# A change to a kernel

A Trainium2 kernel in Tile for eight cores. Each change is traced through the code before it is run; then its result is given, and at the end why.

## The inputs

From the reference program:

~~~python
kernel_name = 'mk_hybrid_d1_jaxref_r8_871ede'
~~~

The reference program's inputs, by name, type and shape, before any split over the cores:

~~~text
L0_attn_a_x: bfloat16 [16, 512, 128]
L0_attn_a_W: bfloat16 [384, 128]
L0_attn_a_b: bfloat16 [384]
L0_attn_b_Wqkv: bfloat16 [384, 128]
L0_attn_b_bqkv: bfloat16 [384]
L0_attn_b_Wout: bfloat16 [128, 128]
L0_attn_b_bout: bfloat16 [128]
L0_attn_b_proj: bfloat16 [16, 8, 64]
L0_ffn_router: bfloat16 [128, 8]
L0_ffn_experts_gate: bfloat16 [8, 128, 64]
L0_ffn_experts_up: bfloat16 [8, 128, 64]
L0_ffn_experts_down: bfloat16 [8, 64, 128]
L0_ffn_shared_gate: bfloat16 [128, 128]
L0_ffn_shared_up: bfloat16 [128, 128]
L0_ffn_shared_down: bfloat16 [128, 128]
~~~

## The kernel

This version passes the check below.

~~~python
from concourse import bass, mybir
F32 = mybir.dt.float32
BF16 = mybir.dt.bfloat16
AF = mybir.ActivationFunctionType
ALU = mybir.AluOpType
AX = mybir.AxisListType
EPS = 1e-5
DELTA = 1e-6
def input_shard_spec():
    return {"L0_attn_a_x": (("core_a", "core_b", "hbm"), None, None)}
class Net:
    def __init__(self, tc, ins, pools):
        self.tc, self.nc, self.ins = tc, tc.nc, {k: v[:] for k, v in ins.items()}
        self.const, self.work, self.small, self.big, self.sm = pools
    def setup(self):
        nc, ins, const = self.nc, self.ins, self.const
        self.xb = const.tile([128, 8, 128], BF16, name="xb")
        xr = ins["L0_attn_a_x"].flatten_outer_dims().rearrange("(n p) c -> p n c", p=128)
        for b in range(2):
            nc.sync.dma_start(out=self.xb[:, 4 * b : 4 * b + 4, :], in_=xr[:, 4 * b : 4 * b + 4, :])
        wa = const.tile([128, 3, 128], BF16, name="wa")
        nc.scalar.dma_start(out=wa[:], in_=ins["L0_attn_a_W"].rearrange("(n p) c -> p n c", p=128))
        ba = const.tile([128, 3], BF16, name="ba")
        nc.scalar.dma_start(out=ba[:], in_=ins["L0_attn_a_b"].rearrange("(n p) -> p n", p=128))
        wb = const.tile([128, 3, 128], BF16, name="wb")
        nc.scalar.dma_start(out=wb[:], in_=ins["L0_attn_b_Wqkv"].rearrange("(n p) c -> p n c", p=128))
        bb = const.tile([128, 3], BF16, name="bb")
        nc.scalar.dma_start(out=bb[:], in_=ins["L0_attn_b_bqkv"].rearrange("(n p) -> p n", p=128))
        self.router = const.tile([128, 8], BF16, name="router")
        nc.sync.dma_start(out=self.router[:], in_=ins["L0_ffn_router"])
        self.wg = const.tile([128, 8, 64], BF16, name="wg")
        nc.sync.dma_start(out=self.wg[:], in_=ins["L0_ffn_experts_gate"].rearrange("e h d -> h e d"))
        self.wu = const.tile([128, 8, 64], BF16, name="wu")
        nc.sync.dma_start(out=self.wu[:], in_=ins["L0_ffn_experts_up"].rearrange("e h d -> h e d"))
        wd0 = const.tile([128, 4, 128], BF16, name="wd0")
        nc.sync.dma_start(
            out=wd0[:], in_=ins["L0_ffn_experts_down"].flatten_outer_dims().rearrange("(n p) c -> p n c", p=128)
        )
        self.sg = const.tile([128, 128], BF16, name="sg")
        nc.sync.dma_start(out=self.sg[:], in_=ins["L0_ffn_shared_gate"])
        self.su = const.tile([128, 128], BF16, name="su")
        nc.sync.dma_start(out=self.su[:], in_=ins["L0_ffn_shared_up"])
        sd0 = const.tile([128, 128], BF16, name="sd0")
        nc.sync.dma_start(out=sd0[:], in_=ins["L0_ffn_shared_down"])
        wo = const.tile([128, 128], BF16, name="wo")
        nc.sync.dma_start(out=wo[:], in_=ins["L0_attn_b_Wout"])
        self.bout = const.tile([1, 128], BF16, name="bout")
        nc.sync.dma_start(out=self.bout[:], in_=ins["L0_attn_b_bout"].unsqueeze(0))
        pj = const.tile([128, 64], BF16, name="pj")
        nc.sync.dma_start(out=pj[:], in_=ins["L0_attn_b_proj"].flatten_outer_dims())
        self.ident = const.tile([128, 128], BF16, name="ident")
        nc.gpsimd.memset(self.ident[:], 0.0)
        nc.gpsimd.affine_select(
            out=self.ident[:], in_=self.ident[:], pattern=[[1, 128]], compare_op=ALU.not_equal,
            fill=1.0, base=0, channel_multiplier=-1,
        )
        self.mhalf = const.tile([128, 4], F32, name="mhalf")
        nc.gpsimd.memset(self.mhalf[:], -0.5)
        mask16 = const.tile([128, 16], F32, name="mask16")
        nc.gpsimd.memset(mask16[:], 1.0)
        nc.gpsimd.affine_select(
            out=mask16[:], in_=mask16[:], pattern=[[-8, 16]], compare_op=ALU.is_ge, fill=0.0, base=0, channel_multiplier=1
        )
        nc.gpsimd.affine_select(
            out=mask16[:], in_=mask16[:], pattern=[[8, 16]], compare_op=ALU.is_ge, fill=0.0, base=7, channel_multiplier=-1
        )
        self.maskm = const.tile([128, 4], F32, name="maskm")
        nc.vector.tensor_reduce(
            out=self.maskm[:], in_=mask16[:].rearrange("p (j m) -> p m j", m=4), axis=AX.X, op=ALU.add
        )
        self.tri = const.tile([128, 128], BF16, name="tri")
        nc.gpsimd.memset(self.tri[:], 1.0)
        nc.gpsimd.affine_select(
            out=self.tri[:], in_=self.tri[:], pattern=[[1, 128]], compare_op=ALU.is_ge, fill=0.0, base=0, channel_multiplier=-1
        )
        self.ones1 = const.tile([1, 128], BF16, name="ones1")
        nc.gpsimd.memset(self.ones1[:], 1.0)
        self.bd = const.tile([128, 2, 9], F32, name="bd")
        nc.gpsimd.memset(self.bd[:], 0.0)
        nc.gpsimd.memset(self.bd[0:64, 0, :], 1.0)
        nc.gpsimd.memset(self.bd[64:128, 1, :], 1.0)
        def aug(w, b, name):
            wm = const.tile([128, 3, 128], BF16, name=name)
            for n in range(3):
                nc.vector.tensor_scalar(
                    out=wm[:, n, 0:127], in0=w[:, n, 0:127], scalar1=w[:, n, 127:128], scalar2=None, op0=ALU.subtract
                )
            nc.vector.tensor_copy(out=wm[:, :, 127], in_=b[:])
            return wm
        wam = aug(wa, ba, "wam")
        wbm = aug(wb, bb, "wbm")
        pt = self.sm.tile([128, 512], BF16, name="pt", tag="sm")
        for n in range(3):
            nc.tensor.transpose(out=pt[:, n * 128 : (n + 1) * 128], in_=wam[:, n, :], identity=self.ident[:])
        nc.tensor.transpose(out=pt[:, 384:512], in_=wbm[:, 2, :], identity=self.ident[:])
        self.wT = const.tile([128, 4, 128], BF16, name="wT")
        nc.vector.tensor_copy(out=self.wT[:], in_=pt[:].rearrange("p (n c) -> p n c", n=4))
        self.wdn = const.tile([128, 4, 128], BF16, name="wdn")
        nc.gpsimd.tensor_scalar(out=self.wdn[:], in0=wd0[:], scalar1=0.5, scalar2=None, op0=ALU.mult)
        self.sdn = const.tile([128, 128], BF16, name="sdn")
        nc.gpsimd.tensor_scalar(out=self.sdn[:], in0=sd0[:], scalar1=0.5, scalar2=None, op0=ALU.mult)
        pt2 = self.sm.tile([128, 128], BF16, name="pt2", tag="sm")
        nc.tensor.transpose(out=pt2[:], in_=wo[:], identity=self.ident[:])
        self.woT = const.tile([128, 128], BF16, name="woT")
        nc.vector.tensor_copy(out=self.woT[:], in_=pt2[:])
        pbd = const.tile([128, 16, 64], BF16, name="pbd")
        nc.vector.tensor_tensor(
            out=pbd[:], in0=pj[:].unsqueeze(1).to_broadcast([128, 16, 64]),
            in1=mask16[:].unsqueeze(2).to_broadcast([128, 16, 64]), op=ALU.mult,
        )
        self.wqk = const.tile([128, 2, 1024], BF16, name="wqk")
        for n in range(2):
            pw = self.big.tile([128, 1024], F32, name="pw", tag="big")
            for hf in range(2):
                nc.tensor.matmul(
                    pw[:, hf * 512 : hf * 512 + 512], lhsT=wbm[:, n, :],
                    rhs=pbd[:, 8 * hf : 8 * hf + 8, :], start=True, stop=True,
                )
            nc.scalar.copy(out=self.wqk[:, n, :], in_=pw[:])
        self.cT, self.ci = [const.tile([128, 256], BF16, name=f"cT{n}") for n in range(3)], 0
        for t in self.cT:
            nc.gpsimd.memset(t[:], 0.0)
        self.sel = const.tile([128, 4, 128], BF16, name="sel")
        nc.gpsimd.memset(self.sel[:], 1.0)
        for base, cm, st in ((0, -64, 1), (63, 64, -1)):
            nc.gpsimd.affine_select(
                out=self.sel[:], in_=self.sel[:], pattern=[[128 * st, 4], [st, 128]], compare_op=ALU.is_ge, fill=0.0,
                base=base, channel_multiplier=cm,
            )
        self.x1 = const.tile([128, 8, 128], F32, name="x1")
        self.x2 = const.tile([128, 8, 128], F32, name="x2")
        self.x3 = const.tile([128, 8, 128], F32, name="x3")
        self.y = const.tile([128, 8, 128], BF16, name="y")
        self.va = [const.tile([128, 4, 16, 9], BF16, name=f"va{b}") for b in range(2)]
        for t in self.va:
            nc.gpsimd.memset(t[:, :, :, 8:9], 1.0)
        self.vb = [const.tile([128, 4, 16, 9], BF16, name=f"vb{b}") for b in range(2)]
        for t in self.vb:
            nc.gpsimd.memset(t[:, :, :, 8:9], 1.0)
        self.kT, self.qe, self.state = [None] * 2, [None] * 2, [None] * 2
    def ln(self, x, nb, augmented, tag):
        nc = self.nc
        st = self.small.tile([128, nb, 6], F32, name="st", tag="st" + tag)
        mv = self.small.tile([128, nb, 2], F32, name="mv", tag="mv" + tag)
        for b in range(nb):
            nc.vector.bn_stats(out=st[:, b, :], in_=x[:, b, :])
        for b in range(nb):
            nc.vector.bn_aggr(out=mv[:, b, :], in_=st[:, b, :])
        ve = self.small.tile([128, nb], F32, name="ve", tag="ve" + tag)
        nc.gpsimd.tensor_scalar(out=ve[:], in0=mv[:, :, 1], scalar1=EPS, scalar2=None, op0=ALU.add)
        rs = self.small.tile([128, nb], F32, name="rs", tag="rs" + tag)
        nc.gpsimd.tensor_tensor(out=rs[:], in0=ve[:], in1=self.mhalf[:, 0:nb], op=ALU.pow)
        nm = self.small.tile([128, nb], F32, name="nm", tag="nm" + tag)
        nc.vector.scalar_tensor_tensor(
            out=nm[:], in0=mv[:, :, 0], scalar=-1.0, in1=rs[:], op0=ALU.mult, op1=ALU.mult
        )
        xn = self.work.tile([128, nb, 128], BF16, name="xn", tag="xn" + tag)
        w = 127 if augmented else 128
        for b in range(nb):
            nc.gpsimd.tensor_scalar(
                out=xn[:, b, 0:w], in0=x[:, b, 0:w], scalar1=rs[:, b : b + 1], scalar2=nm[:, b : b + 1],
                op0=ALU.mult, op1=ALU.add,
            )
        if augmented:
            nc.gpsimd.memset(xn[:, :, 127:128], 1.0)
        pt = self.sm.tile([128, nb * 128], BF16, name="ptx", tag="sm")
        for b in range(nb):
            nc.tensor.transpose(out=pt[:, b * 128 : (b + 1) * 128], in_=xn[:, b, :], identity=self.ident[:])
        xt = self.work.tile([128, nb * 128], BF16, name="xt", tag="xt" + tag)
        nc.vector.tensor_copy(out=xt[:], in_=pt[:])
        return xt
    def qkv_a(self, b):
        nc = self.nc
        xt = self.ln(self.xb[:, 4 * b : 4 * b + 4, :], 4, True, "a")
        pq = self.sm.tile([128, 512], F32, name="pq", tag="sm")
        nc.tensor.matmul(pq[:], lhsT=self.wT[:, 0, :], rhs=xt[:], start=True, stop=True)
        qe = self.work.tile([128, 4, 512], BF16, name="qe", tag="qe")
        for m in range(4):
            if m % 2:
                nc.scalar.activation(out=qe[:, m, :], in_=pq[:], func=AF.Copy, scale=self.maskm[:, m : m + 1])
            else:
                nc.vector.tensor_scalar(
                    out=qe[:, m, :], in0=pq[:], scalar1=self.maskm[:, m : m + 1], scalar2=None, op0=ALU.mult
                )
        pk = self.sm.tile([128, 512], F32, name="pk", tag="sm")
        nc.tensor.matmul(pk[:], lhsT=self.wT[:, 1, :], rhs=xt[:], start=True, stop=True)
        kT = self.work.tile([128, 512], BF16, name="kT", tag="kT")
        nc.scalar.copy(out=kT[:], in_=pk[:])
        pv = self.sm.tile([128, 4, 16, 8], F32, name="pv", tag="sm")
        for j in range(4):
            nc.tensor.matmul(pv[:, j], lhsT=xt[:, j * 128 : j * 128 + 128], rhs=self.wT[:, 2, :], start=True, stop=True)
        nc.vector.tensor_copy(out=self.va[b][:, :, :, 0:8], in_=pv[:])
        self.qe[b], self.kT[b] = qe, kT
    def attn_a(self, b, i):
        nc = self.nc
        qe, kT, va = self.qe[b], self.kT[b], self.va[b]
        o = self.sm.tile([128, 16, 9], F32, name="o", tag="sm")
        for half in range(2):
            ps = []
            for j in range(i + 1):
                s = self.big.tile([128, 1024], F32, name="s", tag="big")
                for r in range(2):
                    p0 = 32 * (2 * half + r)
                    nc.tensor.matmul(
                        s[:, r * 512 : r * 512 + 512], lhsT=kT[p0 : p0 + 32, j * 128 : j * 128 + 128],
                        rhs=qe[p0 : p0 + 32, :, i * 128 : i * 128 + 128], start=True, stop=True,
                    )
                p = self.work.tile([128, 8, 128], BF16, name="p", tag="p", bufs=10)
                nc.scalar.activation(
                    out=p[:].rearrange("p h t -> p (h t)"), in_=s[:], func=AF.Exp, scale=8.0**-0.5
                )
                if j == i:
                    nc.gpsimd.affine_select(
                        out=p[:], in_=p[:], pattern=[[0, 8], [1, 128]], compare_op=ALU.is_ge, fill=0.0,
                        base=0, channel_multiplier=-1,
                    )
                ps.append(p)
            for hh in range(8):
                h = 8 * half + hh
                for j in range(i + 1):
                    nc.tensor.matmul(
                        o[:, h, :], lhsT=ps[j][:, hh, :], rhs=va[:, j, h, :], start=(j == 0), stop=(j == i)
                    )
        rec = self.small.tile([128, 16], F32, name="rec", tag="rec")
        nc.vector.reciprocal(out=rec[:], in_=o[:, :, 8])
        yt = self.work.tile([128, 16, 8], F32, name="yt", tag="yt")
        nc.vector.tensor_tensor(
            out=yt[:], in0=o[:, :, 0:8], in1=rec[:].unsqueeze(2).to_broadcast([128, 16, 8]), op=ALU.mult
        )
        n = 4 * b + i
        nc.gpsimd.tensor_tensor(
            out=self.x1[:, n, :], in0=yt[:].rearrange("p h d -> p (h d)"), in1=self.xb[:, n, :], op=ALU.add
        )
    def ffn(self, xi, xo, u):
        nc = self.nc
        xin = xi[:, 2 * u : 2 * u + 2, :]
        xt = self.ln(xin, 2, False, "f")
        lg = self.sm.tile([128, 2, 8], F32, name="lg", tag="sm")
        for b in range(2):
            nc.tensor.matmul(lg[:, b, :], lhsT=xt[:, b * 128 : b * 128 + 128], rhs=self.router[:], start=True, stop=True)
        mx = self.small.tile([128, 2, 8], F32, name="mx", tag="mx")
        for b in range(2):
            nc.vector.max(out=mx[:, b, :], in_=lg[:, b, :])
        d = self.small.tile([128, 2, 8], F32, name="d", tag="d")
        nc.vector.tensor_tensor(out=d[:], in0=lg[:], in1=mx[:, :, 0:1].to_broadcast([128, 2, 8]), op=ALU.subtract)
        mk = self.small.tile([128, 2, 8], F32, name="mk", tag="mk")
        nc.vector.tensor_tensor(out=mk[:], in0=lg[:], in1=mx[:, :, 1:2].to_broadcast([128, 2, 8]), op=ALU.is_ge)
        e = self.small.tile([128, 2, 8], F32, name="e", tag="e")
        nc.scalar.activation(out=e[:], in_=d[:], func=AF.Exp)
        sm = self.small.tile([128, 2], F32, name="sme", tag="sme")
        nc.vector.tensor_reduce(out=sm[:], in_=e[:], axis=AX.X, op=ALU.add)
        rs = self.small.tile([128, 2], F32, name="rse", tag="rse")
        nc.vector.reciprocal(out=rs[:], in_=sm[:])
        em = self.small.tile([128, 2, 8], F32, name="em", tag="em")
        nc.vector.tensor_tensor(out=em[:], in0=e[:], in1=mk[:], op=ALU.mult)
        cf = self.small.tile([128, 2, 8], BF16, name="cf", tag="cf")
        nc.vector.tensor_tensor(
            out=cf[:], in0=em[:], in1=rs[:].unsqueeze(2).to_broadcast([128, 2, 8]), op=ALU.mult
        )
        g = self.big.tile([128, 4, 256], F32, name="g", tag="big")
        for c in range(4):
            nc.tensor.matmul(g[:, c, :], lhsT=self.wg[:, 2 * c : 2 * c + 2, :], rhs=xt[:], start=True, stop=True)
        th = self.work.tile([128, 4, 256], BF16, name="th", tag="th")
        nc.scalar.activation(out=th[:], in_=g[:], func=AF.Tanh, scale=0.5)
        a = self.work.tile([128, 4, 256], BF16, name="a", tag="a")
        nc.vector.scalar_tensor_tensor(out=a[:], in0=th[:], scalar=1.0, in1=g[:], op0=ALU.add, op1=ALU.mult)
        up = self.big.tile([128, 4, 256], F32, name="up", tag="big")
        for c in range(4):
            nc.tensor.matmul(up[:, c, :], lhsT=self.wu[:, 2 * c : 2 * c + 2, :], rhs=xt[:], start=True, stop=True)
        a2 = self.work.tile([128, 4, 256], BF16, name="a2", tag="a2")
        nc.vector.tensor_tensor(out=a2[:], in0=a[:], in1=up[:], op=ALU.mult)
        cb = self.big.tile([128, 4, 256], F32, name="cb", tag="big")
        pc = self.sm.tile([8, 256], BF16, name="pc", tag="sm")
        for b in range(2):
            nc.tensor.transpose(out=pc[:, b * 128 : b * 128 + 128], in_=cf[:, b, :], identity=self.ident[:])
        ct = self.cT[self.ci % len(self.cT)]
        self.ci += 1
        nc.vector.tensor_copy(out=ct[0:8, :], in_=pc[:])
        for c in range(4):
            nc.tensor.matmul(cb[:, c, :], lhsT=self.sel[:, c, :], rhs=ct[:], start=True, stop=True)
        hr = self.work.tile([128, 4, 256], BF16, name="hr", tag="hr")
        nc.vector.tensor_tensor(out=hr[:], in0=a2[:], in1=cb[:], op=ALU.mult)
        gs = self.sm.tile([128, 2, 256], F32, name="gs", tag="sm")
        nc.tensor.matmul(gs[:, 0, :], lhsT=self.sg[:], rhs=xt[:], start=True, stop=True)
        nc.tensor.matmul(gs[:, 1, :], lhsT=self.su[:], rhs=xt[:], start=True, stop=True)
        ths = self.work.tile([128, 256], BF16, name="ths", tag="ths")
        nc.scalar.activation(out=ths[:], in_=gs[:, 0, :], func=AF.Tanh, scale=0.5)
        as_ = self.work.tile([128, 256], BF16, name="as_", tag="as_")
        nc.vector.scalar_tensor_tensor(out=as_[:], in0=ths[:], scalar=1.0, in1=gs[:, 0, :], op0=ALU.add, op1=ALU.mult)
        hs = self.work.tile([128, 256], BF16, name="hs", tag="hs")
        nc.vector.tensor_tensor(out=hs[:], in0=as_[:], in1=gs[:, 1, :], op=ALU.mult)
        po = self.sm.tile([128, 2, 128], F32, name="po", tag="sm")
        for b in range(2):
            t = slice(b * 128, b * 128 + 128)
            nc.tensor.matmul(po[:, b, :], lhsT=hs[:, t], rhs=self.sdn[:], start=True, stop=False)
            for c in range(4):
                nc.tensor.matmul(po[:, b, :], lhsT=hr[:, c, t], rhs=self.wdn[:, c, :], start=False, stop=(c == 3))
        nc.vector.tensor_tensor(out=xo[:, 2 * u : 2 * u + 2, :], in0=po[:], in1=xin, op=ALU.add)
    def attn_b(self, u):
        nc = self.nc
        b, half_seq = u // 2, u % 2
        xin = self.x2[:, 2 * u : 2 * u + 2, :]
        xt = self.ln(xin, 2, True, "b")
        vb = self.vb[b][:, 2 * half_seq : 2 * half_seq + 2]
        pv = self.sm.tile([128, 2, 16, 8], F32, name="pvb", tag="sm")
        for c in range(2):
            nc.tensor.matmul(pv[:, c], lhsT=xt[:, c * 128 : c * 128 + 128], rhs=self.wT[:, 3, :], start=True, stop=True)
        nc.scalar.copy(out=vb[:, :, :, 0:8], in_=pv[:])
        feats = []
        for n in range(2):
            f = self.work.tile([128, 8, 256], BF16, name=f"f{n}", tag=f"f{n}")
            for hf in range(2):
                pf = self.big.tile([128, 4, 256], F32, name="pf", tag="big")
                for c in range(4):
                    w0 = (4 * hf + c) * 128
                    nc.tensor.matmul(pf[:, c, :], lhsT=self.wqk[:, n, w0 : w0 + 128], rhs=xt[:], start=True, stop=True)
                nc.scalar.activation(out=f[:, 4 * hf : 4 * hf + 4, :], in_=pf[:], func=AF.Relu)
            feats.append(f)
        qf, kf = feats
        kt = self.work.tile([128, 2, 1024], BF16, name="kt", tag="kt")
        for c in range(2):
            pf = self.big.tile([128, 1024], F32, name="pkt", tag="big")
            for hf in range(2):
                nc.tensor.matmul(
                    pf[:, hf * 512 : hf * 512 + 512], lhsT=xt[:, c * 128 : c * 128 + 128],
                    rhs=self.wqk[:, 1, hf * 512 : hf * 512 + 512], start=True, stop=True,
                )
            nc.scalar.activation(out=kt[:, c, :], in_=pf[:], func=AF.Relu)
        pt = None
        cx = self.work.tile([128, 2, 16, 8], BF16, name="cx", tag="cx")
        for c in range(2):
            first = half_seq == 0 and c == 0
            last = half_seq == 1 and c == 1
            t = slice(c * 128, c * 128 + 128)
            aws = []
            for hf in range(2):
                pa = self.big.tile([128, 2, 4, 128], F32, name="pa", tag="big")
                for pr in range(4):
                    for par in range(2):
                        p0 = 64 * par
                        nc.tensor.matmul(
                            pa[:, par, pr, :], lhsT=kf[p0 : p0 + 64, 4 * hf + pr, t],
                            rhs=qf[p0 : p0 + 64, 4 * hf + pr, t], start=True, stop=True,
                        )
                aw = self.work.tile([128, 2, 4, 128], BF16, name="aw", tag="aw")
                nc.vector.tensor_tensor(
                    out=aw[:].rearrange("p a b t -> p (a b) t"), in0=pa[:].rearrange("p a b t -> p (a b) t"),
                    in1=self.tri[:].unsqueeze(1).to_broadcast([128, 8, 128]), op=ALU.mult,
                )
                aws.append(aw)
            o = self.sm.tile([128, 16, 9], F32, name="ob", tag="sm")
            for pr in range(8):
                if not first:
                    nc.tensor.matmul(
                        o[:, 2 * pr : 2 * pr + 2, :], lhsT=qf[:, pr, t], rhs=self.state[b][1][:, pr],
                        start=True, stop=False,
                    )
                for par in range(2):
                    nc.tensor.matmul(
                        o[:, 2 * pr + par, :], lhsT=aws[pr // 4][:, par, pr % 4, :], rhs=vb[:, c, 2 * pr + par, :],
                        start=first, stop=first or par == 1,
                    )
            if not last:
                sp = self.sm.tile([128, 8, 2, 9], F32, name="sp", tag="sm")
                for pr in range(8):
                    nc.tensor.matmul(
                        sp[:, pr], lhsT=kt[:, c, pr * 128 : pr * 128 + 128], rhs=vb[:, c, 2 * pr : 2 * pr + 2, :],
                        start=True, stop=True,
                    )
                sf = self.work.tile([128, 8, 18], F32, name="sf", tag="sf")
                spv = sp[:].rearrange("p a b d -> p a (b d)")
                if first:
                    nc.vector.tensor_copy(out=sf[:], in_=spv)
                else:
                    nc.vector.tensor_tensor(out=sf[:], in0=spv, in1=self.state[b][0][:], op=ALU.add)
                sb = self.work.tile([128, 8, 2, 9], BF16, name="sb", tag="sb")
                nc.gpsimd.tensor_tensor(
                    out=sb[:].rearrange("p a b d -> p a (b d)"), in0=sf[:],
                    in1=self.bd[:].rearrange("p b d -> p (b d)").unsqueeze(1).to_broadcast([128, 8, 18]), op=ALU.mult,
                )
                self.state[b] = (sf, sb)
            nrm = self.small.tile([128, 16], F32, name="nrm", tag="nrm")
            nc.vector.tensor_scalar(out=nrm[:], in0=o[:, :, 8], scalar1=DELTA, scalar2=None, op0=ALU.add)
            rec = self.small.tile([128, 16], F32, name="recb", tag="recb")
            nc.vector.reciprocal(out=rec[:], in_=nrm[:])
            nc.vector.tensor_tensor(
                out=cx[:, c], in0=o[:, :, 0:8], in1=rec[:].unsqueeze(2).to_broadcast([128, 16, 8]), op=ALU.mult
            )
        pt = self.sm.tile([128, 256], BF16, name="ptc", tag="sm")
        for c in range(2):
            nc.tensor.transpose(
                out=pt[:, c * 128 : c * 128 + 128], in_=cx[:, c].rearrange("p h d -> p (h d)"), identity=self.ident[:]
            )
        ct = self.work.tile([128, 256], BF16, name="ct", tag="ct")
        nc.vector.tensor_copy(out=ct[:], in_=pt[:])
        po = self.sm.tile([128, 2, 128], F32, name="pob", tag="sm")
        for c in range(2):
            nc.tensor.matmul(po[:, c, :], lhsT=ct[:, c * 128 : c * 128 + 128], rhs=self.woT[:], start=True, stop=False)
            nc.tensor.matmul(po[:, c, :], lhsT=self.ones1[:], rhs=self.bout[:], start=False, stop=True)
        nc.vector.tensor_tensor(out=self.x3[:, 2 * u : 2 * u + 2, :], in0=po[:], in1=xin, op=ALU.add)
def kernel(tc, ins, outs):
    nc = tc.nc
    with (
        tc.sbuf_pool(name="const", bufs=1) as const,
        tc.sbuf_pool(name="work", bufs=2) as work,
        tc.sbuf_pool(name="pp", bufs=2) as pp,
        tc.sbuf_pool(name="small", bufs=3) as small,
        tc.psum_pool(name="big", bufs=3) as big,
        tc.psum_pool(name="sm", bufs=2) as sm,
    ):
        del pp
        net = Net(tc, ins, (const, work, small, big, sm))
        work_tile = work.tile
        net.setup()
        net.qkv_a(0)
        net.qkv_a(1)
        for b in range(2):
            for i in range(4):
                net.attn_a(b, i)
            for u in (2 * b, 2 * b + 1):
                net.ffn(net.x1, net.x2, u)
                net.attn_b(u)
                net.ffn(net.x3, net.y, u)
        every = const.tile([128, 8, 8, 128], BF16, name="every")
        with tc.collective(replica_groups=[list(range(8))], shared_outs=[every[:]], sems=1) as cc:
            (recv,) = cc.sems
            inc = cc.remote_dma_broadcast_einops(
                every[:].rearrange("p r n c -> p r (n c)"), net.y[:].rearrange("p n c -> p (n c)"),
                remote_sem=recv, repeat="R p f -> S p R f",
            )
            cc.wait_inc(recv, inc, acquire=[every[:]])
        outv = outs[0][:].flatten_outer_dims().rearrange("(m p) c -> p m c", p=128)
        ev = every[:].rearrange("p r n c -> p (r n) c")
        for q in range(4):
            eng = nc.sync if q % 2 == 0 else nc.scalar
            eng.dma_start(out=outv[:, 16 * q : 16 * q + 16, :], in_=ev[:, 16 * q : 16 * q + 16, :])
~~~

## The check

Each version is built for the chip and then run in the instruction-level simulator with its race detector on. The run must end, and the outputs must be finite and agree with the reference within bounds. A version can fail by a data race, a semaphore race, a deadlock, NaN or inf, wrong values, a read of memory that it has not written, or a refusal by the build. The simulator fills memory that was never written with NaN and refuses most reads of bytes that still belong to an earlier tile. Tile gives a tile its slot at its first write; tiles of one tag take their slots in the order in which the code first writes them, while other ready work may be reordered; a deadlock over slots is found when the kernel is built.

## Change 1, to the kernel above

~~~diff
--- before.py
+++ after.py
@@ -12,12 +12,13 @@
     def __init__(self, tc, ins, pools):
         self.tc, self.nc, self.ins = tc, tc.nc, {k: v[:] for k, v in ins.items()}
         self.const, self.work, self.small, self.big, self.sm = pools
+        self.wide_ok = False
     def setup(self):
         nc, ins, const = self.nc, self.ins, self.const
-        self.xb = const.tile([128, 8, 128], BF16, name="xb")
+        self.xb = const.tile([128, 2, 4, 128], BF16, name="xb")
         xr = ins["L0_attn_a_x"].flatten_outer_dims().rearrange("(n p) c -> p n c", p=128)
         for b in range(2):
-            nc.sync.dma_start(out=self.xb[:, 4 * b : 4 * b + 4, :], in_=xr[:, 4 * b : 4 * b + 4, :])
+            nc.sync.dma_start(out=self.xb[:, b], in_=xr[:, 4 * b : 4 * b + 4, :])
         wa = const.tile([128, 3, 128], BF16, name="wa")
         nc.scalar.dma_start(out=wa[:], in_=ins["L0_attn_a_W"].rearrange("(n p) c -> p n c", p=128))
         ba = const.tile([128, 3], BF16, name="ba")
@@ -127,14 +128,14 @@
                 out=self.sel[:], in_=self.sel[:], pattern=[[128 * st, 4], [st, 128]], compare_op=ALU.is_ge, fill=0.0,
                 base=base, channel_multiplier=cm,
             )
-        self.x1 = const.tile([128, 8, 128], F32, name="x1")
-        self.x2 = const.tile([128, 8, 128], F32, name="x2")
-        self.x3 = const.tile([128, 8, 128], F32, name="x3")
-        self.y = const.tile([128, 8, 128], BF16, name="y")
+        self.x1 = const.tile([128, 2, 4, 128], F32, name="x1")
+        self.x2 = const.tile([128, 2, 4, 128], F32, name="x2")
+        self.x3 = const.tile([128, 2, 4, 128], F32, name="x3")
+        self.y = const.tile([128, 2, 4, 128], BF16, name="y")
         self.va = [const.tile([128, 4, 16, 9], BF16, name=f"va{b}") for b in range(2)]
         for t in self.va:
             nc.gpsimd.memset(t[:, :, :, 8:9], 1.0)
-        self.vb = [const.tile([128, 4, 16, 9], BF16, name=f"vb{b}") for b in range(2)]
+        self.vb = [const.tile([128, 2, 16, 9], BF16, name=f"vb{b}") for b in range(2)]
         for t in self.vb:
             nc.gpsimd.memset(t[:, :, :, 8:9], 1.0)
         self.kT, self.qe, self.state = [None] * 2, [None] * 2, [None] * 2
@@ -147,7 +148,7 @@
         for b in range(nb):
             nc.vector.bn_aggr(out=mv[:, b, :], in_=st[:, b, :])
         ve = self.small.tile([128, nb], F32, name="ve", tag="ve" + tag)
-        nc.gpsimd.tensor_scalar(out=ve[:], in0=mv[:, :, 1], scalar1=EPS, scalar2=None, op0=ALU.add)
+        nc.vector.tensor_scalar(out=ve[:], in0=mv[:, :, 1], scalar1=EPS, scalar2=None, op0=ALU.add)
         rs = self.small.tile([128, nb], F32, name="rs", tag="rs" + tag)
         nc.gpsimd.tensor_tensor(out=rs[:], in0=ve[:], in1=self.mhalf[:, 0:nb], op=ALU.pow)
         nm = self.small.tile([128, nb], F32, name="nm", tag="nm" + tag)
@@ -169,9 +170,22 @@
         xt = self.work.tile([128, nb * 128], BF16, name="xt", tag="xt" + tag)
         nc.vector.tensor_copy(out=xt[:], in_=pt[:])
         return xt
+    def wide(self, mm, ev):
+        if self.wide_ok:
+            t = self.big.tile([128, 4, 256], F32, name="wd", tag="big")
+            for k in range(4):
+                mm(t[:, k, :], k)
+            ev(t[:], 0, 4)
+        else:
+            for h in range(2):
+                t = self.sm.tile([128, 2, 256], F32, name="wn", tag="sm")
+                for k in range(2):
+                    mm(t[:, k, :], 2 * h + k)
+                ev(t[:], 2 * h, 2 * h + 2)
     def qkv_a(self, b):
         nc = self.nc
-        xt = self.ln(self.xb[:, 4 * b : 4 * b + 4, :], 4, True, "a")
+        xt = self.ln(self.xb[:, b], 4, True, "a")
+        yield 4.0
         pq = self.sm.tile([128, 512], F32, name="pq", tag="sm")
         nc.tensor.matmul(pq[:], lhsT=self.wT[:, 0, :], rhs=xt[:], start=True, stop=True)
         qe = self.work.tile([128, 4, 512], BF16, name="qe", tag="qe")
@@ -191,10 +205,11 @@
             nc.tensor.matmul(pv[:, j], lhsT=xt[:, j * 128 : j * 128 + 128], rhs=self.wT[:, 2, :], start=True, stop=True)
         nc.vector.tensor_copy(out=self.va[b][:, :, :, 0:8], in_=pv[:])
         self.qe[b], self.kT[b] = qe, kT
+        yield 2.0
     def attn_a(self, b, i):
         nc = self.nc
         qe, kT, va = self.qe[b], self.kT[b], self.va[b]
-        o = self.sm.tile([128, 16, 9], F32, name="o", tag="sm")
+        o = self.sm.tile([128, 16, 9], F32, name="o", tag="o", bufs=1)
         for half in range(2):
             ps = []
             for j in range(i + 1):
@@ -205,7 +220,7 @@
                         s[:, r * 512 : r * 512 + 512], lhsT=kT[p0 : p0 + 32, j * 128 : j * 128 + 128],
                         rhs=qe[p0 : p0 + 32, :, i * 128 : i * 128 + 128], start=True, stop=True,
                     )
-                p = self.work.tile([128, 8, 128], BF16, name="p", tag="p", bufs=10)
+                p = self.work.tile([128, 8, 128], BF16, name="p", tag="p", bufs=12)
                 nc.scalar.activation(
                     out=p[:].rearrange("p h t -> p (h t)"), in_=s[:], func=AF.Exp, scale=8.0**-0.5
                 )
@@ -215,6 +230,7 @@
                         base=0, channel_multiplier=-1,
                     )
                 ps.append(p)
+                yield 1.0
             for hh in range(8):
                 h = 8 * half + hh
                 for j in range(i + 1):
@@ -227,14 +243,15 @@
         nc.vector.tensor_tensor(
             out=yt[:], in0=o[:, :, 0:8], in1=rec[:].unsqueeze(2).to_broadcast([128, 16, 8]), op=ALU.mult
         )
-        n = 4 * b + i
         nc.gpsimd.tensor_tensor(
-            out=self.x1[:, n, :], in0=yt[:].rearrange("p h d -> p (h d)"), in1=self.xb[:, n, :], op=ALU.add
-        )
+            out=self.x1[:, b, i, :], in0=yt[:].rearrange("p h d -> p (h d)"), in1=self.xb[:, b, i, :], op=ALU.add
+        )
+        yield 0.1
     def ffn(self, xi, xo, u):
         nc = self.nc
-        xin = xi[:, 2 * u : 2 * u + 2, :]
+        xin = xi[:, :, u, :]
         xt = self.ln(xin, 2, False, "f")
+        yield 3.0
         lg = self.sm.tile([128, 2, 8], F32, name="lg", tag="sm")
         for b in range(2):
             nc.tensor.matmul(lg[:, b, :], lhsT=xt[:, b * 128 : b * 128 + 128], rhs=self.router[:], start=True, stop=True)
@@ -257,29 +274,35 @@
         nc.vector.tensor_tensor(
             out=cf[:], in0=em[:], in1=rs[:].unsqueeze(2).to_broadcast([128, 2, 8]), op=ALU.mult
         )
-        g = self.big.tile([128, 4, 256], F32, name="g", tag="big")
-        for c in range(4):
-            nc.tensor.matmul(g[:, c, :], lhsT=self.wg[:, 2 * c : 2 * c + 2, :], rhs=xt[:], start=True, stop=True)
         th = self.work.tile([128, 4, 256], BF16, name="th", tag="th")
-        nc.scalar.activation(out=th[:], in_=g[:], func=AF.Tanh, scale=0.5)
         a = self.work.tile([128, 4, 256], BF16, name="a", tag="a")
-        nc.vector.scalar_tensor_tensor(out=a[:], in0=th[:], scalar=1.0, in1=g[:], op0=ALU.add, op1=ALU.mult)
-        up = self.big.tile([128, 4, 256], F32, name="up", tag="big")
-        for c in range(4):
-            nc.tensor.matmul(up[:, c, :], lhsT=self.wu[:, 2 * c : 2 * c + 2, :], rhs=xt[:], start=True, stop=True)
         a2 = self.work.tile([128, 4, 256], BF16, name="a2", tag="a2")
-        nc.vector.tensor_tensor(out=a2[:], in0=a[:], in1=up[:], op=ALU.mult)
-        cb = self.big.tile([128, 4, 256], F32, name="cb", tag="big")
+        hr = self.work.tile([128, 4, 256], BF16, name="hr", tag="hr")
+        def mm_g(ap, c):
+            nc.tensor.matmul(ap, lhsT=self.wg[:, 2 * c : 2 * c + 2, :], rhs=xt[:], start=True, stop=True)
+        def ev_g(t, k0, k1):
+            nc.scalar.activation(out=th[:, k0:k1], in_=t, func=AF.Tanh, scale=0.5)
+            nc.vector.scalar_tensor_tensor(
+                out=a[:, k0:k1], in0=th[:, k0:k1], scalar=1.0, in1=t, op0=ALU.add, op1=ALU.mult
+            )
+        def mm_u(ap, c):
+            nc.tensor.matmul(ap, lhsT=self.wu[:, 2 * c : 2 * c + 2, :], rhs=xt[:], start=True, stop=True)
+        def ev_u(t, k0, k1):
+            nc.vector.tensor_tensor(out=a2[:, k0:k1], in0=a[:, k0:k1], in1=t, op=ALU.mult)
+        self.wide(mm_g, ev_g)
+        yield 2.0
+        self.wide(mm_u, ev_u)
+        yield 2.0
         pc = self.sm.tile([8, 256], BF16, name="pc", tag="sm")
         for b in range(2):
             nc.tensor.transpose(out=pc[:, b * 128 : b * 128 + 128], in_=cf[:, b, :], identity=self.ident[:])
         ct = self.cT[self.ci % len(self.cT)]
         self.ci += 1
         nc.vector.tensor_copy(out=ct[0:8, :], in_=pc[:])
-        for c in range(4):
-            nc.tensor.matmul(cb[:, c, :], lhsT=self.sel[:, c, :], rhs=ct[:], start=True, stop=True)
-        hr = self.work.tile([128, 4, 256], BF16, name="hr", tag="hr")
-        nc.vector.tensor_tensor(out=hr[:], in0=a2[:], in1=cb[:], op=ALU.mult)
+        def mm_c(ap, c):
+            nc.tensor.matmul(ap, lhsT=self.sel[:, c, :], rhs=ct[:], start=True, stop=True)
+        def ev_c(t, k0, k1):
+            nc.vector.tensor_tensor(out=hr[:, k0:k1], in0=a2[:, k0:k1], in1=t, op=ALU.mult)
         gs = self.sm.tile([128, 2, 256], F32, name="gs", tag="sm")
         nc.tensor.matmul(gs[:, 0, :], lhsT=self.sg[:], rhs=xt[:], start=True, stop=True)
         nc.tensor.matmul(gs[:, 1, :], lhsT=self.su[:], rhs=xt[:], start=True, stop=True)
@@ -289,19 +312,24 @@
         nc.vector.scalar_tensor_tensor(out=as_[:], in0=ths[:], scalar=1.0, in1=gs[:, 0, :], op0=ALU.add, op1=ALU.mult)
         hs = self.work.tile([128, 256], BF16, name="hs", tag="hs")
         nc.vector.tensor_tensor(out=hs[:], in0=as_[:], in1=gs[:, 1, :], op=ALU.mult)
+        yield 1.5
+        self.wide(mm_c, ev_c)
+        yield 2.0
         po = self.sm.tile([128, 2, 128], F32, name="po", tag="sm")
         for b in range(2):
             t = slice(b * 128, b * 128 + 128)
             nc.tensor.matmul(po[:, b, :], lhsT=hs[:, t], rhs=self.sdn[:], start=True, stop=False)
             for c in range(4):
                 nc.tensor.matmul(po[:, b, :], lhsT=hr[:, c, t], rhs=self.wdn[:, c, :], start=False, stop=(c == 3))
-        nc.vector.tensor_tensor(out=xo[:, 2 * u : 2 * u + 2, :], in0=po[:], in1=xin, op=ALU.add)
+        nc.vector.tensor_tensor(out=xo[:, :, u, :], in0=po[:], in1=xin, op=ALU.add)
+        yield 1.5
     def attn_b(self, u):
         nc = self.nc
-        b, half_seq = u // 2, u % 2
-        xin = self.x2[:, 2 * u : 2 * u + 2, :]
+        first, last = u == 0, u == 3
+        xin = self.x2[:, :, u, :]
         xt = self.ln(xin, 2, True, "b")
-        vb = self.vb[b][:, 2 * half_seq : 2 * half_seq + 2]
+        yield 3.0
+        vb = self.vb[u % 2]
         pv = self.sm.tile([128, 2, 16, 8], F32, name="pvb", tag="sm")
         for c in range(2):
             nc.tensor.matmul(pv[:, c], lhsT=xt[:, c * 128 : c * 128 + 128], rhs=self.wT[:, 3, :], start=True, stop=True)
@@ -310,54 +338,58 @@
         for n in range(2):
             f = self.work.tile([128, 8, 256], BF16, name=f"f{n}", tag=f"f{n}")
             for hf in range(2):
-                pf = self.big.tile([128, 4, 256], F32, name="pf", tag="big")
-                for c in range(4):
+                def mm_f(ap, c, n=n, hf=hf):
                     w0 = (4 * hf + c) * 128
-                    nc.tensor.matmul(pf[:, c, :], lhsT=self.wqk[:, n, w0 : w0 + 128], rhs=xt[:], start=True, stop=True)
-                nc.scalar.activation(out=f[:, 4 * hf : 4 * hf + 4, :], in_=pf[:], func=AF.Relu)
+                    nc.tensor.matmul(ap, lhsT=self.wqk[:, n, w0 : w0 + 128], rhs=xt[:], start=True, stop=True)
+                def ev_f(t, k0, k1, f=f, hf=hf):
+                    nc.scalar.activation(out=f[:, 4 * hf + k0 : 4 * hf + k1, :], in_=t, func=AF.Relu)
+                self.wide(mm_f, ev_f)
+                yield 1.5
             feats.append(f)
         qf, kf = feats
-        kt = self.work.tile([128, 2, 1024], BF16, name="kt", tag="kt")
-        for c in range(2):
-            pf = self.big.tile([128, 1024], F32, name="pkt", tag="big")
-            for hf in range(2):
-                nc.tensor.matmul(
-                    pf[:, hf * 512 : hf * 512 + 512], lhsT=xt[:, c * 128 : c * 128 + 128],
-                    rhs=self.wqk[:, 1, hf * 512 : hf * 512 + 512], start=True, stop=True,
-                )
-            nc.scalar.activation(out=kt[:, c, :], in_=pf[:], func=AF.Relu)
-        pt = None
+        if not last:
+            kt = self.work.tile([128, 2, 1024], BF16, name="kt", tag="kt")
+            for c in range(2):
+                def mm_k(ap, k, c=c):
+                    nc.tensor.matmul(
+                        ap, lhsT=xt[:, c * 128 : c * 128 + 128], rhs=self.wqk[:, 1, k * 256 : k * 256 + 256],
+                        start=True, stop=True,
+                    )
+                def ev_k(t, k0, k1, c=c):
+                    nc.scalar.activation(
+                        out=kt[:, c, k0 * 256 : k1 * 256], in_=t.rearrange("p a b -> p (a b)"), func=AF.Relu
+                    )
+                self.wide(mm_k, ev_k)
+            yield 2.0
         cx = self.work.tile([128, 2, 16, 8], BF16, name="cx", tag="cx")
         for c in range(2):
-            first = half_seq == 0 and c == 0
-            last = half_seq == 1 and c == 1
             t = slice(c * 128, c * 128 + 128)
-            aws = []
+            aw = self.work.tile([128, 2, 2, 4, 128], BF16, name="aw", tag="aw")
             for hf in range(2):
-                pa = self.big.tile([128, 2, 4, 128], F32, name="pa", tag="big")
+                pas = [self.sm.tile([128, 4, 128], F32, name="pa", tag="sm") for _ in range(2)]
                 for pr in range(4):
                     for par in range(2):
                         p0 = 64 * par
                         nc.tensor.matmul(
-                            pa[:, par, pr, :], lhsT=kf[p0 : p0 + 64, 4 * hf + pr, t],
+                            pas[par][:, pr, :], lhsT=kf[p0 : p0 + 64, 4 * hf + pr, t],
                             rhs=qf[p0 : p0 + 64, 4 * hf + pr, t], start=True, stop=True,
                         )
-                aw = self.work.tile([128, 2, 4, 128], BF16, name="aw", tag="aw")
-                nc.vector.tensor_tensor(
-                    out=aw[:].rearrange("p a b t -> p (a b) t"), in0=pa[:].rearrange("p a b t -> p (a b) t"),
-                    in1=self.tri[:].unsqueeze(1).to_broadcast([128, 8, 128]), op=ALU.mult,
-                )
-                aws.append(aw)
+                for par in range(2):
+                    nc.vector.tensor_tensor(
+                        out=aw[:, hf, par], in0=pas[par][:],
+                        in1=self.tri[:].unsqueeze(1).to_broadcast([128, 4, 128]), op=ALU.mult,
+                    )
+            yield 2.5
             o = self.sm.tile([128, 16, 9], F32, name="ob", tag="sm")
             for pr in range(8):
                 if not first:
                     nc.tensor.matmul(
-                        o[:, 2 * pr : 2 * pr + 2, :], lhsT=qf[:, pr, t], rhs=self.state[b][1][:, pr],
+                        o[:, 2 * pr : 2 * pr + 2, :], lhsT=qf[:, pr, t], rhs=self.state[c][1][:, pr],
                         start=True, stop=False,
                     )
                 for par in range(2):
                     nc.tensor.matmul(
-                        o[:, 2 * pr + par, :], lhsT=aws[pr // 4][:, par, pr % 4, :], rhs=vb[:, c, 2 * pr + par, :],
+                        o[:, 2 * pr + par, :], lhsT=aw[:, pr // 4, par, pr % 4, :], rhs=vb[:, c, 2 * pr + par, :],
                         start=first, stop=first or par == 1,
                     )
             if not last:
@@ -367,18 +399,18 @@
                         sp[:, pr], lhsT=kt[:, c, pr * 128 : pr * 128 + 128], rhs=vb[:, c, 2 * pr : 2 * pr + 2, :],
                         start=True, stop=True,
                     )
-                sf = self.work.tile([128, 8, 18], F32, name="sf", tag="sf")
+                sf = self.work.tile([128, 8, 18], F32, name="sf", tag=f"sf{c}")
                 spv = sp[:].rearrange("p a b d -> p a (b d)")
                 if first:
                     nc.vector.tensor_copy(out=sf[:], in_=spv)
                 else:
-                    nc.vector.tensor_tensor(out=sf[:], in0=spv, in1=self.state[b][0][:], op=ALU.add)
-                sb = self.work.tile([128, 8, 2, 9], BF16, name="sb", tag="sb")
+                    nc.vector.tensor_tensor(out=sf[:], in0=spv, in1=self.state[c][0][:], op=ALU.add)
+                sb = self.work.tile([128, 8, 2, 9], BF16, name="sb", tag=f"sb{c}")
                 nc.gpsimd.tensor_tensor(
                     out=sb[:].rearrange("p a b d -> p a (b d)"), in0=sf[:],
                     in1=self.bd[:].rearrange("p b d -> p (b d)").unsqueeze(1).to_broadcast([128, 8, 18]), op=ALU.mult,
                 )
-                self.state[b] = (sf, sb)
+                self.state[c] = (sf, sb)
             nrm = self.small.tile([128, 16], F32, name="nrm", tag="nrm")
             nc.vector.tensor_scalar(out=nrm[:], in0=o[:, :, 8], scalar1=DELTA, scalar2=None, op0=ALU.add)
             rec = self.small.tile([128, 16], F32, name="recb", tag="recb")
@@ -386,6 +418,7 @@
             nc.vector.tensor_tensor(
                 out=cx[:, c], in0=o[:, :, 0:8], in1=rec[:].unsqueeze(2).to_broadcast([128, 16, 8]), op=ALU.mult
             )
+            yield 1.5
         pt = self.sm.tile([128, 256], BF16, name="ptc", tag="sm")
         for c in range(2):
             nc.tensor.transpose(
@@ -397,35 +430,57 @@
         for c in range(2):
             nc.tensor.matmul(po[:, c, :], lhsT=ct[:, c * 128 : c * 128 + 128], rhs=self.woT[:], start=True, stop=False)
             nc.tensor.matmul(po[:, c, :], lhsT=self.ones1[:], rhs=self.bout[:], start=False, stop=True)
-        nc.vector.tensor_tensor(out=self.x3[:, 2 * u : 2 * u + 2, :], in0=po[:], in1=xin, op=ALU.add)
+        nc.vector.tensor_tensor(out=self.x3[:, :, u, :], in0=po[:], in1=xin, op=ALU.add)
+        yield 1.5
+def run(tasks):
+    done, live, pending = {}, [], list(tasks)
+    now = 0.0
+    while pending or live:
+        for t in list(pending):
+            if all(d in done for d in t[1]):
+                pending.remove(t)
+                live.append([max([done[d] for d in t[1]], default=0.0), len(tasks) - len(pending), t[0], t[2]()])
+        live.sort(key=lambda x: x[:2])
+        cur = live[0]
+        now = cur[0]
+        try:
+            cur[0] += next(cur[3])
+        except StopIteration:
+            live.pop(0)
+            done[cur[2]] = now
 def kernel(tc, ins, outs):
     nc = tc.nc
     with (
         tc.sbuf_pool(name="const", bufs=1) as const,
         tc.sbuf_pool(name="work", bufs=2) as work,
-        tc.sbuf_pool(name="pp", bufs=2) as pp,
         tc.sbuf_pool(name="small", bufs=3) as small,
-        tc.psum_pool(name="big", bufs=3) as big,
-        tc.psum_pool(name="sm", bufs=2) as sm,
+        tc.psum_pool(name="big", bufs=2) as big,
+        tc.psum_pool(name="sm", bufs=3) as sm,
     ):
-        del pp
         net = Net(tc, ins, (const, work, small, big, sm))
-        work_tile = work.tile
         net.setup()
-        net.qkv_a(0)
-        net.qkv_a(1)
-        for b in range(2):
-            for i in range(4):
-                net.attn_a(b, i)
-            for u in (2 * b, 2 * b + 1):
-                net.ffn(net.x1, net.x2, u)
-                net.attn_b(u)
-                net.ffn(net.x3, net.y, u)
+        tasks = [("q0", [], lambda: net.qkv_a(0)), ("q1", [], lambda: net.qkv_a(1))]
+        prev = "q1"
+        for i in range(4):
+            for b in range(2):
+                tasks.append((f"A{b}{i}", [prev], lambda b=b, i=i: net.attn_a(b, i)))
+                prev = f"A{b}{i}"
+        def after(gen):
+            yield from gen
+        for u in range(4):
+            tasks.append((f"F{u}", [f"A0{u}", f"A1{u}"], lambda u=u: net.ffn(net.x1, net.x2, u)))
+            tasks.append((f"B{u}", [f"F{u}"] + ([f"B{u-1}"] if u else []), lambda u=u: net.attn_b(u)))
+            tasks.append((f"G{u}", [f"B{u}"], lambda u=u: net.ffn(net.x3, net.y, u)))
+        def a_done():
+            net.wide_ok = True
+            yield 0.0
+        tasks.append(("Adone", [prev], a_done))
+        run(tasks)
         every = const.tile([128, 8, 8, 128], BF16, name="every")
         with tc.collective(replica_groups=[list(range(8))], shared_outs=[every[:]], sems=1) as cc:
             (recv,) = cc.sems
             inc = cc.remote_dma_broadcast_einops(
-                every[:].rearrange("p r n c -> p r (n c)"), net.y[:].rearrange("p n c -> p (n c)"),
+                every[:].rearrange("p r n c -> p r (n c)"), net.y[:].rearrange("p b n c -> p (b n c)"),
                 remote_sem=recv, repeat="R p f -> S p R f",
             )
             cc.wait_inc(recv, inc, acquire=[every[:]])
~~~

### Trace

1. Hunks in order.
 - `Net.__init__` gains `wide_ok`. `xb`, `x1`, `x2`, `x3` and `y` become `[128, 2, 4, 128]`. `vb` shrinks to `[128, 2, 16, 9]`.
 - `ve` in `ln` moves from gpsimd to vector.
 - New `wide`: one "big" tile (4 KiB), or two "sm" tiles of 2 KiB each.
 - `qkv_a`, `attn_a`, `ffn` and `attn_b` become generators. `o` gets tag "o" with bufs=1, and `p` goes from 10 to 12 bufs.
 - `ffn`: `xin = xi[:, :, u, :]`; g, up and cb go through `wide`.
 - `attn_b`: the chunk is u and c is the batch. Features and `kt` use `wide`, `kt` is skipped for u=3, `pa` becomes two "sm" tiles, `aw` is one larger tile, `state` is indexed by c, and the tags become `sf{c}` and `sb{c}`.
 - New `run`; "big" goes from 3 to 2 bufs, "sm" from 2 to 3; pool `pp` is gone; `y` is flattened as `p b n c -> p (b n c)`.

2. PSUM space. "big" holds 2 x 4 KiB = 4 banks. "sm" has 3 slots, whose largest tiles (`gs`, `pq`, `wn`, `pa`) are 512 fp32 = 2 KiB, so 3 banks. `o` is 16 x 9 x 4 = 576 bytes, padded to 1 bank. The sum is 8 banks, the 8 that the Trainium skill's PSUM page gives per partition. It fits exactly. SBUF growth is about 4 KiB for `p`, 4 KiB for `aw` and under 2 KiB for the state tags. The large tiles (`every` 16 KiB, `p` 24 KiB, features 16 KiB, `x1` to `x3` 12 KiB, `qe`, `aw` and kt 8 KiB each, ffn tiles about 16 KiB) leave it below the limit.

3. Do the new indices name the same data? The old row was n = 4b+i, and the new one is `[:, b, i, :]`. The load `out=self.xb[:, b], in_=xr[:, 4*b:4*b+4, :]` has shape [128, 4, 128] on both sides. `xi[:, :, u, :]` is [128, 2, 128], so `x[:, b, :]` in `ln` takes batch b, chunk u. The ffn works per token, so regrouping tokens changes nothing. Output `xo[:, :, u, :]` matches `po` [128, 2, 128]. Flattening `(b n c)` of `y` gives offset (4b+n)*128, the old order. Indices agree.

4. Is the linear-attention recurrence kept? Old: batch b, with chunks in the order half_seq, c; first at chunk 0, last at chunk 3. New: unit u is the chunk and c the batch. At u=0 `first` is true, and `state[c]` is only written. At u=1, `rhs=self.state[c][1][:, pr]` reads the state that batch c wrote at u=0, and `sf` adds `self.state[c][0]`. At u=3 `last` skips the update, and `kt` is read only under `if not last`. B{u} depends on B{u-1}, so trace order is chunk order. `vb[u % 2]` has its ones column from the memset, its other 8 columns from `nc.scalar.copy(out=vb[:, :, :, 0:8], ...)`, and `vb[:, c, h, :]` selects batch c. This matches.

5. Closures in `wide`. `mm` and `ev` are called at once, inside the call, so late binding cannot bite; n, hf, f and c are bound as defaults where they loop. Narrow case, h=1: `ev(t[:], 2, 4)` writes `th[:, 2:4]`, [128, 2, 256], equal to t. Features: `f[:, 4*hf+2 : 4*hf+4]`. `kt[:, c, 512:1024]` against `t.rearrange("p a b -> p (a b)")` is 512 wide. All four quarters are covered in either mode. Each vector op takes only one PSUM input (`t`), as the PSUM page requires.

6. Row tiles. `kf[p0:p0+64]` with p0 = 0 or 64 places two row tiles, and the PSUM page warns that different row tiles must not write one bank at once. Can they here? `pas[par]` gives each parity its own tile, and two live tiles never share a bank. In `attn_a`, `s[:, r*512 : ...]` still gives r=0 and r=1 separate banks of one 4 KiB tile. Every other matmul has a contraction that is not split into rows of one bank. This closes.

7. `has_written`. With `o` in attn_b, `start=True` at each pr clears the whole bank's bits, but pr-1 is then complete, because its par matmuls come earlier in the queue and the PSUM page says matmuls land in issue order. In `attn_a`, h runs outermost and j innermost, so only one group is open; between the halves other PE work enters the trace, but into other banks, since `o` owns its own tag. In `wide` every matmul is both start and stop. Clean.

8. Slot deadlock: which tiles stay live across a `yield`? For "sm": `lg`, `wn`, `pc`, `gs`, `po`, `pvb`, `pa`, `ob`, `sp`, `ptc`, `ptx`, `pq`, `pk` and `pv` all get their last read before the next yield. The most held together is two (`pas`, or `ob` with `sp`) of 3. "big" tiles are evacuated inside their segment. `o` crosses yields, but the A tasks form one chain through `prev`, so the next `o` is first written after the previous `yt` in the trace. `p` peaks at 4 per half. None closes a cycle.

9. The ffn tiles `xt` ("xtf"), `a`, `a2`, `cf`, `hs` do cross yields, with bufs=2 in work. Can three ffn generators be live? Times from `run`:
 - q0 and q1 end at 6.0. A(b,i) lasts 2(i+1)+0.1, so the ends are A00 8.1, A10 10.2, A01 14.3, A11 18.4, A02 24.5, A12 30.6, A03 38.7, A13 46.8.
 - An ffn lasts 3+2+2+1.5+2+1.5 = 12. attn_b lasts 3+6+2+8+1.5 = 20.5, and 18.5 at u=3.
 - F0 10.2–22.2, F1 18.4–30.4, F2 30.6–42.6, F3 46.8–58.8.
 - B0 22.2–42.7, B1 42.7–63.2, B2 63.2–83.7, B3 83.7–102.2.
 - G0 42.7–54.7, G1 63.2–75.2, G2 83.7–95.7, G3 102.2–114.2.
 At most two overlap (F0 with F1; G0 with F3). F1 ends at 30.4 before F2 starts at 30.6, and F2 at 42.6 before G0 at 42.7. Two slots suffice for every tag. `cT` has three tiles in rotation, so with two live ffns no `ct` is overwritten between its write and `mm_c`.

10. attn_b tags: only one B is live, so `xtb`, `f0`, `f1`, `kt`, `aw` and `cx` with 2 slots are enough. `sf{c}`: the new tile needs the second slot while the old one is read; by u=2 the first has no later reader. `qe` and `kT` have two tiles for two batches, never reallocated. Closed.

11. Scheduler code. `pending` is iterated over a copy; `live` is never empty at `cur = live[0]`, since every dependency names an earlier task. `x[:2]` has a unique second entry. Each generator's `qe, kT, va` are read on its first `next`, after q1 is done. `Adone` sets `wide_ok` at 46.8, after the last `s` is traced; the switch falls between complete `wide` calls. `after` is unused.

12. Producers. F{u} waits for A0u and A1u, so both `x1[:, b, u, :]` writes precede the reads in trace order; B reads `x2` after F, and G reads `x3` after B. The broadcast of `y` follows all tasks. `ve` on vector is a plain fp32 SBUF add, legal there, read by the gpsimd pow under a Tile dependency.

13. Weighing. The riskiest new access is `xt` of the interleaved ffn generators in two "xtf" slots. The dependency `[f"F{u}"] + [f"B{u-1}"]` and the A chain keep at most two alive, by the times in step 9. No fault was found in shapes, recurrence, banks or slots. The forecast is a pass.

Verdict before the run: it passes the check (chance of passing: 88 in 100).

### Result

The version passed the check.

## Why change 1 passed

A near version deadlocked:

~~~text
concourse.bass_interp.DeadlockException: Deadlock detected!
Tile sf_1682 (needed by I-1683, InstTensorTensor from kernel.py::407) is waiting for a slot of tag 'sf' (without tag= or offset=, a tile's tag is its name) of pool 'work' (bufs=2); all of that tag's slots are held by sf_1116, sf_1251.
If the tiles on a line above must be live at the same time, raise bufs= for their tag or give some of them another tag.
Core 0, ins I-1685, InstTensorTensor from kernel.py::409 deadlocked waiting for instruction I-1683, InstTensorTensor from kernel.py::407 to complete in instruction I-1685
[cut]
~~~

From that version to this one:

~~~diff
--- before.py
+++ after.py
@@ -400,5 +400,5 @@
                         start=True, stop=True,
                     )
-                sf = self.work.tile([128, 8, 18], F32, name="sf", tag="sf")
+                sf = self.work.tile([128, 8, 18], F32, name="sf", tag=f"sf{c}")
                 spv = sp[:].rearrange("p a b d -> p a (b d)")
                 if first:
@@ -406,5 +406,5 @@
                 else:
                     nc.vector.tensor_tensor(out=sf[:], in0=spv, in1=self.state[c][0][:], op=ALU.add)
-                sb = self.work.tile([128, 8, 2, 9], BF16, name="sb", tag="sb")
+                sb = self.work.tile([128, 8, 2, 9], BF16, name="sb", tag=f"sb{c}")
                 nc.gpsimd.tensor_tensor(
                     out=sb[:].rearrange("p a b d -> p a (b d)"), in0=sf[:],
~~~

The easiest break is the running state. After the change both batches advance together, so each `sf` of u=0 and u=1 must live until the next u reads it in `in1=self.state[c][0][:]`. The line that keeps it right is `tag=f"sf{c}"`.

The rule, from the message, is that tiles of one tag share its slots: 'work' has bufs=2. With the single tag "sf", u=0 writes an `sf` for c=0 and one for c=1, and both are still to be read. The u=1, c=0 `tensor_tensor` needs a third slot. It reads the c=0 tile itself, and the c=1 tile is last read by the u=1, c=1 `tensor_tensor`, which itself first writes an `sf` and so takes its slot only after this one, so neither slot can come free. The message says this: `sf_1682`, needed by I-1683, waits while `sf_1116` and `sf_1251` (likely those two) hold the slots, and I-1685 waits on I-1683.

With one tag per c, each has two slots, one for the old state and one for the new. At u=2 the u=0 tile has no reader left.

The original kernel also had a single "sf" tag, but it finished one batch before starting the next, so only the old and new state of one chain were needed.

The same edit for `sb` is likely not needed: the `o` matmuls are the last readers of `self.state[c][1]` and come before the new `sb`. Not run alone.

On a chip. No chip run of this version is shown, and a pass in the simulator leaves that open.

The trace in hindsight. Step 10 decided it: "the new tile needs the second slot while the old one is read; by u=2 the first has no later reader". It gives the slot count of `sf{c}`, without counting what a single shared tag would do. Step 9 is false in "`cf`, `hs` do cross yields, with bufs=2 in work": `cf` comes from `self.small`, which has bufs=3, and step 9's list leaves out `hr`, which also crosses a yield. Two live ffn generators still fit. Step 9's times recount correctly: F2 starts at 30.6 after F1 ends at 30.4, and G0 at 42.7 after F2 ends at 42.6. The pass settles the slot doubts for this build. Step 13 ranked `xt` as riskiest, while the near version failed on `sf`.

To carry over. When a change interleaves chains that each carry state in a rotating Tile tag, count per tag the old state of every chain plus the new tile being written, and compare that with bufs.
